# A change to a kernel

A Trainium2 kernel in raw Bass. Each change is traced through the code before it is run; then its result is given, and at the end why.

## The inputs

The reference program's inputs, by name, type and shape:

~~~text
x: float32 [16, 112, 256]
ctx_1024: float32 [16, 375, 256]
mask_Bx1xSxS2_ff1: float32 [16, 1, 112, 375]
g_xattn: float32 [2]
g_ffn: float32 [2]
L0_xattn_Wq: float32 [256, 1024]
L0_xattn_Wk: float32 [256, 1024]
L0_xattn_Wv: float32 [256, 1024]
L0_xattn_Wo: float32 [1024, 256]
L0_xattn_bo: float32 [256]
L0_ffn_w_gate: float32 [768, 256]
L0_ffn_w_up: float32 [768, 256]
L0_ffn_w_down: float32 [256, 768]
L1_xattn_wq_w: float32 [256, 256]
L1_xattn_wq_b: float32 [256]
L1_xattn_wk_w: float32 [256, 256]
L1_xattn_wk_b: float32 [256]
L1_xattn_wv_w: float32 [256, 256]
L1_xattn_wv_b: float32 [256]
L1_xattn_wo_w: float32 [256, 256]
L1_xattn_wo_b: float32 [256]
L1_ffn_norm_weight: float32 [256]
L1_ffn_router_w: float32 [8, 256]
L1_ffn_sw1: float32 [256, 1024]
L1_ffn_sb1: float32 [1024]
L1_ffn_sw2: float32 [1024, 256]
L1_ffn_sb2: float32 [256]
L1_ffn_ew1: float32 [8, 256, 1024]
L1_ffn_eb1: float32 [8, 1024]
L1_ffn_ew2: float32 [8, 1024, 256]
L1_ffn_eb2: float32 [8, 256]
~~~

## The kernel

This version passes the check below. Parts that the changes do not touch are left out, as marked.

~~~python
import concourse.bass as bass
from concourse import mybir
from contextlib import ExitStack
F32 = mybir.dt.float32
F16 = mybir.dt.float16
U32 = mybir.dt.uint32
I32 = mybir.dt.int32
ALU = mybir.AluOpType
ACT = mybir.ActivationFunctionType
AX = mybir.AxisListType
B, S, D, NC = 16, 112, 256, 375
T = B * S
KD = D // 128
NKV, KV = 3, 125
# ... lines 15 to 19 left out
OC0 = FF0 // 128
FF1 = 1024
# ... lines 22 to 33 stand in the diff
GW = TG * S
NP = H // 2
WS = 32.0
MAGIC = 12582912.0
QMAX = 32767.0
UQ = 65536.0
def wait(eng, sem, n):
    if not (isinstance(n, int) and n <= 0):
        eng.wait_ge(sem, n)
class Chain:
    def __init__(self, eng, sem):
        self.eng, self.sem, self.n = eng, sem, 0
# ... lines 46 to 49 left out
def make_allocators(nc, ctx):
    def sb(name, shape, dt=F32):
        return ctx.enter_context(nc.sbuf_tensor(name, shape, dt))
    def ps(name, shape, dt=F32):
        return ctx.enter_context(nc.psum_tensor(name, shape, dt))
    def sem(name):
        return ctx.enter_context(nc.semaphore(name))
# ... lines 57 to 65 left out
        sb, ps, sem = make_allocators(nc, ctx)
# ... lines 67 to 81 left out
def norm_phase(nc, tag, x_res, ident32, xh, xl, n_out=None, rms_w=None, quant=None, weights=((), 0), start=None,
               quantiser=None):
    with ExitStack() as ctx:
        sb, ps, sem = make_allocators(nc, ctx)
# ... lines 86 to 91 left out
        tmp = sb(f"{tag}_tmp", [S, B])
# ... lines 93 to 99 left out
        scaled, w_hi, w_lo, rms_in, tanh_done = (sem(f"{tag}_{n}") for n in (
            "scaled", "w_hi", "w_lo", "rms_in", "tanh_done"))
        chain, var_ready, std_ready = sem(f"{tag}_chain"), sem(f"{tag}_var_ready"), sem(f"{tag}_std_ready")
# ... lines 103 to 240 left out
def attention0_phase(nc, A, x_res, xh, xl, ident32, tanh_g, ctx16, start):
    SC = float(DH0) ** -0.5 / (WS * WS)
    PW = 384
    with ExitStack() as ctx:
        sb, ps, sem = make_allocators(nc, ctx)
# ... lines 246 to 256 left out
        gate = sb("a0_gate", [S, 1])
# ... lines 258 to 543 left out
        sb, ps, sem = make_allocators(nc, ctx)
# ... lines 545 to 552 left out
        gate = sb("f0_gate", [S, 1])
# ... lines 554 to 712 left out
class WeightQuantiser:
    NAMES = ("L0_ffn_w_up", "L0_ffn_w_gate", "L0_ffn_w_down")
    def __init__(self, nc, A, wup, wgt, wdn, ident32):
        self.nc, self.A, self.out, self.ident32 = nc, A, (wup, wgt, wdn), ident32
# ... lines 717 to 726 left out
         self.lo_done) = (sem(f"qw_{n}") for n in ("chain", "scales", "divided", "rounded", "whole", "ready",
                                                   "transposed", "hi_done", "lo_done"))
# ... lines 729 to 749 left out
        link = Chain(dve, self.chain)
# ... lines 751 to 779 left out
    def transpose(self, pe):
        for n, (m, k, c0, srcs) in enumerate(self.groups):
            pe.wait_ge(self.ready, m + 1)
            wait(pe, self.lo_done, n - 3)
            for i, s in enumerate(srcs):
                mm = self.nc.tensor.transpose(self.tp[:, n % 4, i * 128:(i + 1) * 128], self.q[:, s:s + 128],
# ... lines 786 to 793 left out
    def low(self, dve):
        for n, (m, k, c0, srcs) in enumerate(self.groups):
            w = 128 * len(srcs)
            dve.wait_ge(self.hi_done, n + 1)
# ... lines 798 to 804 stand in the diff
    HD = HG * DH1
    VW = DH1 + 1
    PW = 384
    with ExitStack() as ctx:
        sb, ps, sem = make_allocators(nc, ctx)
# ... lines 810 to 815 left out
        bias = sb("a1_bias", [128, 3, KD])
        bias_q = sb("a1_bias_q", [128, 2, KD])
        bo, bo_g = sb("a1_bo", [S, D]), sb("a1_bo_g", [S, D])
        gate = sb("a1_gate", [S, 1])
# ... lines 820 to 829 left out
        pt = sb("a1_pt", [KV, 2, 2, 2, NKV, 128], F16)
        nb = sb("a1_nb", [S, 2, 2])
# ... lines 832 to 838 stand in the diff
        ps_o = ps("a1_ps_o", [128, 512])
# ... lines 840 to 849 stand in the diff
        JOBS = [("K0", 1), ("K1", 1), ("OT", -1), ("W", -1), ("Q", 1), ("V0", 1), ("V1", 1), None]
# ... lines 851 to 863 left out
        def heads(p):
            base = 8 * (p // 4) + 4 * (p % 4 // 2) + p % 2
# ... lines 866 to 868 left out
        def _(sp):
            def load(b):
                if b >= 2:
                    sp.wait_ge(job_done, NUMBER["V1", b - 2] + 1)
                sp.dma_start(cx[:, b % 2, :, :, :].rearrange("p a k n -> p (a k n)"), ctx16[b]
                             ).then_inc(ctx_in[b % 2], 16)
                wait(sp, masked, NP * (b - 1))
                sp.dma_start(maskt[:, b % 2, :], A["mask"][b]).then_inc(mask_in[b % 2], 16)
# ... lines 877 to 885 stand in the diff
            for b in range(1, B):
# ... lines 887 to 1039 left out
                    probabilities_low(g - 1)
        @block.gpsimd
# ... lines 1042 to 1048 stand in the diff
            pool.wait_ge(own_made, 1)
            for r in range(4):
# ... lines 1051 to 1053 left out
            pool.wait_ge(bo_scaled, 1)
            for b in range(B):
                nc.gpsimd.tensor_tensor(x_res[:, b, :], x_res[:, b, :], bo_g[:], ALU.add).then_inc(bo_added, 1)
        @block.vector
        def _(dve):
# ... lines 1059 to 1120 left out
            nc.vector.tensor_scalar(bo_g[:], bo[:], tanh_g[0:S, 1:2], None, ALU.mult).then_inc(bo_scaled, 1)
# ... lines 1122 to 1125 left out
            for g in range(SLOTS):
                if g < G:
                    maxima(g)
                for name, b in slot_job(g):
# ... lines 1130 to 1149 stand in the diff
        idxf = sb("m_idxf", [S, B, 2])
        num_e, num_t = sb("m_num_e", [128, E]), sb("m_num_t", [128, MAXT])
# ... lines 1152 to 1191 stand in the diff
        block = ctx.enter_context(nc.Block())
        def source(c):
            return (E if c < 4 else c // 4 - 1), c % 4
        def place(part, c):
# ... lines 1196 to 1204 left out
        def scale_of(c):
            e, q = source(c)
            return nws[:, q:q + 1] if q < KD else WS
        @block.sync
# ... lines 1209 to 1233 stand in the diff
            nc.gpsimd.memset(before[:], 1.0).then_inc(numbered, 1)
            pool.wait_ge(numbered, 1)
            nc.gpsimd.affine_select(out=before[:], in_=before[:], compare_op=ALU.is_gt, fill=0.0, base=0,
                                    pattern=[[1, 128]], channel_multiplier=-1).then_inc(consts, 1)
            nc.gpsimd.memset(ones[:], 1.0).then_inc(consts, 1)
            nc.gpsimd.iota(num_e[:], pattern=[[1, E]], base=0, channel_multiplier=0,
                           allow_small_or_imprecise_dtypes=True).then_inc(consts, 1)
            nc.gpsimd.iota(num_t[:], pattern=[[1, MAXT]], base=0, channel_multiplier=0,
# ... lines 1242 to 1258 stand in the diff
                if g < 2:
                    pe.wait_ge(normed, TG * (g + 1))
                else:
                    pe.wait_ge(normed_act, TG * (g - 1))
                for k in range(KD):
                    j = g * KD + k
                    wait(pe, x_lo, j - 3)
                    for i in range(TG):
                        mm = nc.tensor.transpose(p2[:, j % 4, i * S:(i + 1) * S],
                                                 norm[:, g * TG + i, k * 128:(k + 1) * 128], ident32[0:S, 0:S])
                    mm.then_inc(x_transposed, 1)
            def route():
                pe.wait_ge(rw_ready, 1)
                pe.wait_ge(x_lo, NG * KD)
                for t in range(B):
                    tt, c = slice(t * S, (t + 1) * S), t * 2 * E
                    wide = [rw[:, k].rearrange("p a e -> p (a e)") for k in range(KD)]
                    nc.tensor.matmul(px[0:S, 0, c:c + 2 * E], xh[:, 0, tt], wide[0], start=True, stop=False)
                    for k in range(KD):
                        nc.tensor.matmul(px[0:S, 0, c:c + E], xl[:, k, tt], rw[:, k, 0, :], start=False, stop=False)
# ... lines 1279 to 1285 stand in the diff
                                          both[:].rearrange("p t e -> p (t e)"), start=True, stop=True)
                mm.then_inc(ranked, 1)
            def move_weights():
                pe.wait_ge(wts_ready, 1)
                pe.wait_ge(chain, COUNTED)
                for g in range(NG):
                    wait(pe, wt_lo, g - 1)
                    for i in range(TG):
# ... lines 1294 to 1299 stand in the diff
                if n == 0:
                    pe.wait_ge(w_lo, KD)
                wait(pe, relu_done, n - 1)
                jj = slice(j * 128, (j + 1) * 128)
                products(nc, p1[:, n % 2, 0:GW], [
                    (w1[0][k][:, SHARED, jj], w1[1][k][:, SHARED, jj], xh[:, k, g * GW:(g + 1) * GW],
                     xl[:, k, g * GW:(g + 1) * GW]) for k in range(KD)]).then_inc(up_done, 1)
            def second(n):
# ... lines 1308 to 1317 left out
                for i in range(TG):
                    ii, r = slice(i * S, (i + 1) * S), n % RING
                    for part, (a, b) in enumerate(((hh, 0), (hh, 1), (hl, 0))):
                        mm = nc.tensor.matmul(p2[0:S, i, 0:D], a[:, r, ii], w2[:, SHARED, j, b, :],
                                              start=(j == 0 and part == 0), stop=False)
                    if j == HC1 - 1:
                        for part, (a, b) in enumerate(((0, 0), (0, 1), (1, 0))):
                            mm = nc.tensor.matmul(p2[0:S, i, 0:D], wT[:, a, g * TG + i, :], b2[:, b], start=False,
# ... lines 1326 to 1332 left out
            for n in range(LAG, STEPS + LAG):
                if n < STEPS:
                    up(n)
                second(n - LAG)
                if n == RANK_AT:
# ... lines 1338 to 1343 stand in the diff
                act.wait_ge(arrived[c % LB], 16 * (c // LB + 1))
                if c >= NW - 4 + KD:
                    act.wait_ge(down_done, STEPS)
                elif c >= NW - 4:
                    act.wait_ge(up_done, STEPS)
                nc.scalar.activation(place(0, c), staged(c), ACT.Copy, scale=scale_of(c)).then_inc(w_hi, 1)
# ... lines 1350 to 1354 left out
            def hidden(n):
# ... lines 1356 to 1358 left out
                nc.scalar.activation(h32[:, n % 2, :], p1[:, n % 2, 0:GW], ACT.Relu, bias=b1[:, E, j:j + 1],
                                     scale=1.0 / WS).then_inc(relu_done, 1)
# ... lines 1361 to 1363 left out
            act.wait_ge(small_in, NSMALL)
            nc.scalar.activation(nws[:], nw[:], ACT.Copy, scale=WS).then_inc(nw_ready, 1)
            act.wait_ge(nw_ready, 1)
            for k in range(KD):
                nc.scalar.activation(rw[:, k, 0, :], rw32[:, k, :], ACT.Copy, scale=nws[:, k:k + 1]).then_inc(rw_hi, 1)
            split(0)
            act.wait_ge(var_ready, 1)
            nc.scalar.activation(small[:, 1, :], small[:, 0, :], ACT.Sqrt).then_inc(std_ready, 1)
# ... lines 1372 to 1378 stand in the diff
                nc.scalar.activation(norm[:, t, 0:D], norm[:, t, 0:D], ACT.Identity, bias=small[:, 7, t:t + 1],
                                     scale=small[:, 6, t:t + 1]).then_inc(normed_act, 1)
# ... lines 1381 to 1388 left out
            nc.scalar.activation(prob[:], lg[:], ACT.Exp, scale=-1.0 / WS).then_inc(exp_done, 1)
            hidden(2)
            split(3)
            for n in range(3, STEPS):
                hidden(n)
# ... lines 1394 to 1400 stand in the diff
                                             px[0:E, g % 2, 0:GW], ACT.Copy).then_inc(wt_hi, 1)
            for c in range(STEPS - 3, NW):
                split(c)
        @block.vector
        def _(dve):
            def split(c):
                dve.wait_ge(w_hi, c + 1)
                nc.vector.scalar_tensor_tensor(out=place(1, c), in0=staged(c), scalar=scale_of(c), in1=place(0, c),
                                               op0=ALU.mult, op1=ALU.subtract).then_inc(w_lo, 1)
            def low_x(g):
                for k in range(KD):
                    j = g * KD + k
                    dve.wait_ge(x_hi, j + 1)
                    nc.vector.tensor_tensor(xl[:, k, g * GW:(g + 1) * GW], p2[:, j % 4, 0:GW],
                                            xh[:, k, g * GW:(g + 1) * GW], ALU.subtract).then_inc(x_lo, 1)
            def low(n):
                dve.wait_ge(h_hi, n + 1)
# ... lines 1418 to 1428 stand in the diff
                    nc.vector.tensor_tensor(wT[0:E, 1, g * TG:(g + 1) * TG, :].rearrange("p t s -> p (t s)"),
                                            px[0:E, g % 2, 0:GW],
                                            wT[0:E, 0, g * TG:(g + 1) * TG, :].rearrange("p t s -> p (t s)"),
                                            ALU.subtract).then_inc(wt_lo, 1)
            stat = Chain(dve, stat_chain)
            link = Chain(dve, chain)
            bias = Chain(dve, bias_chain)
            var, std, rstd, var2, std2, r2, scale, shift = (small[:, i, :] for i in range(8))
# ... lines 1437 to 1458 left out
            reciprocal_root(var, std, rstd, 1)
            stat(nc.vector.tensor_tensor(tmp[:, :, 1], rstd, rstd, ALU.mult))
# ... lines 1461 to 1467 stand in the diff
            stat(nc.vector.tensor_tensor(scale, rstd, r2, ALU.mult))
            nc.vector.scalar_tensor_tensor(out=shift, in0=mv[:, :, 0], scalar=-1.0, in1=scale, op0=ALU.mult,
                                           op1=ALU.mult).then_inc(scale_ready, 1)
            dve.wait_ge(kept, 16 * B)
            for t in range(HALF):
                nc.vector.tensor_scalar(norm[:, t, 0:D], norm[:, t, 0:D], mv[:, t, 0:1], small[:, 6, t:t + 1],
                                        ALU.subtract, ALU.mult).then_inc(normed, 1)
# ... lines 1475 to 1496 left out
            for t in range(B):
                last = nc.vector.max_index(idx[:, t, :], top[:, t, :], prob[:, t, :])
# ... lines 1499 to 1505 stand in the diff
            link(nc.vector.tensor_tensor(den[:], top[:, :, 0], top[:, :, 1], ALU.add))
            nc.vector.tensor_tensor(both[:], hot[:, 0], hot[:, 1], ALU.add).then_inc(both_ready, 1)
            link(nc.vector.tensor_scalar(den[:], den[:], 1e-6, None, ALU.add))
# ... lines 1509 to 1522 stand in the diff
            nc.vector.tensor_copy(slot[:], px[0:S, 1, 0:B * E].rearrange("p (t e) -> p t e", t=B))
            src, turn = count[:], 0
            for step in (1, 2, 4, 8):
                dst = sums[:, turn]
# ... lines 1527 to 1533 stand in the diff
            link(nc.vector.tensor_scalar(tiles[:], tiles[:], MAGIC, None, ALU.add))
            link(nc.vector.tensor_scalar(tiles[:], tiles[:], -MAGIC, None, ALU.add))
# ... lines 1536 to 1548 left out
            split(6)
            move_low()
# ... lines 1551 to 1558 stand in the diff
                    low(n)
                for c in CHUNKS.get(n, ()):
# ... lines 1561 to 1612 stand in the diff
            experts = [pe.snap(pe.value_load(tile_expert[0:1, n:n + 1], min_val=0, max_val=8 ** PACK - 1))
                       for n in range(NPACK)]
            w1f = [[w1[part][k][:].rearrange("p e n -> p (e n)") for k in range(KD)] for part in range(2)]
# ... lines 1616 to 1620 left out
            def transpose(i):
                pe.wait_ge(xt_in[i % XR], 16 * (i // XR + 1))
                wait(pe, x_lo, i - 1)
                for k in range(KD):
                    mm = nc.tensor.transpose(px[:, i % 2, k * 128:(k + 1) * 128],
# ... lines 1626 to 1667 left out
        def _(act):
# ... lines 1669 to 1672 left out
            def relu(i, j):
# ... lines 1674 to 1677 left out
                nc.scalar.activation(h32[:, 2 * (i % 2) + c, (j % 4) * 128:(j % 4 + 1) * 128],
                                     p1[:, 2 * (i % 2) + c, (j % 4) * 128:(j % 4 + 1) * 128], ACT.Relu,
                                     bias=tile_b1[:, i, j:j + 1], scale=1.0 / WS).then_inc(relu_done, 1)
# ... lines 1681 to 1697 left out
        def _(dve):
            def split_x(i):
# ... lines 1700 to 1714 stand in the diff
                nc.vector.tensor_tensor(hl[:, i % HR, c * 512:(c + 1) * 512], h32[:, 2 * (i % 2) + c, :],
# ... lines 1716 to 1732 stand in the diff
                if 1 <= i <= MAXT:
                    low(i - 1, 1)
                if i > LAG:
                    result(i - LAG - 1)
                if i + 1 < MAXT:
# ... lines 1738 to 1782 stand in the diff
        "x": g["x"].reshape(T, D),
        "ctxT": g["ctx_1024"].reshape(B * NC, D).T.reshape(KD, 128, B * NC),
# ... lines 1785 to 1789 left out
    w1 = np.concatenate([g["L1_ffn_ew1"], g["L1_ffn_sw1"][None]]).reshape(E + 1, KD, 128, FF1)
    w2 = np.concatenate([g["L1_ffn_ew2"], g["L1_ffn_sw2"][None]]).reshape(E + 1, HC1, 128, D)
# ... lines 1792 to 1815 left out
~~~

## The check

Each version is built for the chip and then run in the instruction-level simulator with its race detector on. The run must end, and the outputs must be finite and agree with the reference within bounds. A version can fail by a data race, a semaphore race, a deadlock, NaN or inf, wrong values, a read of memory that it has not written, or a refusal by the build. The simulator fills memory that was never written with NaN and refuses most reads of bytes that still belong to an earlier tile.

## Change 1, to the kernel above

~~~diff
--- before.py
+++ after.py
@@ -22,12 +22,12 @@
 HC1 = FF1 // 128
 E = 8
 MAXT = (2 * T + E * 127) // 128
-ROW = D + 1 + E
 PACK = 7
 NPACK = (MAXT + PACK - 1) // PACK
 W1N, W2N = KD * FF1, HC1 * D
 WN = W1N + W2N
 CH, LB = 1024, 3
+XR = 3
 QBLK = 32
 TG = 4
 NG = B // TG
@@ -798,7 +798,7 @@
             self.nc.vector.scalar_tensor_tensor(out=self.out[m][:, 1, k, c0:c0 + w], in0=self.tp[:, n % 4, 0:w],
                                                 scalar=WS, in1=self.out[m][:, 0, k, c0:c0 + w], op0=ALU.mult,
                                                 op1=ALU.subtract).then_inc(self.lo_done, 1)
-def attention1_phase(nc, A, x_res, xh, xl, ident32, ident16, tanh_g, ctx16, xg, out, kept, cleared):
+def attention1_phase(nc, A, x_res, xh, xl, ident32, ident16, tanh_g, ctx16, out, kept):
     SC = float(DH1) ** -0.5 / (WS * WS)
     FILL = -1.0e9 / SC
     HG = 8
@@ -832,7 +832,6 @@
         rinv = sb("a1_rinv", [S, H])
         on = sb("a1_on", [S, D])
         pad = sb("a1_pad", [S, 1])
-        zeros = sb("a1_zeros", [128, ROW])
         oth, otl = sb("a1_oth", [128, KD, S], F16), sb("a1_otl", [128, KD, S], F16)
         ps_s = ps("a1_ps_s", [128, 2, 512])
         ps_t = ps("a1_ps_t", [128, 4, 512])
@@ -840,10 +839,10 @@
         ps_j = ps("a1_ps_j", [128, 512])
         names = ("small_in", "zeroed", "own_made", "scored", "masked", "max_ready", "exp_done", "p_transposed",
                  "pt_hi", "hi_taken", "pt_lo", "pv_done", "job_done", "q_masked", "job_hi", "job_lo", "o_ready",
-                 "chain", "bias_ready", "bo_scaled", "bo_added", "zeros_made")
+                 "chain", "bias_ready", "bo_scaled", "bo_added")
         (small_in, zeroed, own_made, scored, masked, max_ready, exp_done, p_transposed, pt_hi, hi_taken, pt_lo,
-         pv_done, job_done, q_masked, job_hi, job_lo, o_ready, chain, bias_ready, bo_scaled, bo_added,
-         zeros_made) = (sem(f"a1_{n}") for n in names)
+         pv_done, job_done, q_masked, job_hi, job_lo, o_ready, chain, bias_ready, bo_scaled,
+         bo_added) = (sem(f"a1_{n}") for n in names)
         ctx_in = [sem(f"a1_ctx_in{i}") for i in range(2)]
         mask_in = [sem(f"a1_mask_in{i}") for i in range(2)]
         FIRST = [("K0", 0), ("Q", 0), ("K1", 0), ("V0", 0), ("V1", 0)]
@@ -877,9 +876,6 @@
             sp.dma_start(bias_in[:], A["L1_qkv_bT"]).then_inc(small_in, 16)
             load(0)
             sp.dma_start(bo[:], A["L1_xattn_wo_b"].partition_broadcast(S)).then_inc(small_in, 16)
-            sp.wait_ge(zeros_made, 1)
-            sp.dma_start(xg.rearrange("(p r) d -> p r d", p=128),
-                         zeros[:].unsqueeze(1).to_broadcast([128, MAXT, ROW])).then_inc(cleared, 16)
             def keep(b):
                 sp.wait_ge(job_lo, NUMBER["W", b] + 1)
                 sp.dma_start(out[b], x_res[:, b, :]).then_inc(kept, 16)
@@ -1042,7 +1038,6 @@
         def _(pool):
             for buffer in (qh, ql, pt, p32, vl):
                 nc.gpsimd.memset(buffer[:], 0.0).then_inc(zeroed, 1)
-            nc.gpsimd.memset(zeros[:], 0.0).then_inc(zeros_made, 1)
             nc.gpsimd.memset(vh[:], 1.0).then_inc(zeroed, 1)
             nc.gpsimd.tensor_scalar(neg16[:], ident16[:], -1.0, 0.0, ALU.mult, ALU.add).then_inc(zeroed, 1)
             nc.gpsimd.memset(own[:], 0.0).then_inc(own_made, 1)
@@ -1130,20 +1125,23 @@
                     low(name, b)
                 if 0 <= g - 2 < G and (g - 2) % NP == NP - 1:
                     normalise((g - 2) // NP)
-def moe_front_phase(nc, A, x_full, xh, xl, ident32, tanh_g, w1, w2, tile_expert, tile_hot, tile_b1, xg, out, kept,
-                    cleared):
+def moe_front_phase(nc, A, x_all, xh, xl, ident32, tanh_g, w1, w2, tile_expert, tile_b1, pick, share, target, xt32,
+                    xt_in, rows, out, kept):
     LAG, RING = 3, 4
     NW = 4 * (E + 1)
     SHARED = E - 1
     with ExitStack() as ctx:
         sb, ps, sem = make_allocators(nc, ctx)
-        norm = x_full
+        norm = x_all[0:S]
+        where = norm[:].rearrange("p t d -> p (t d)").bitcast(F16)
+        at_row = where[:, 0:2 * B * 128].rearrange("p (n r) -> p n r", r=128)
+        at_tile = where[:, 2 * B * 128:2 * B * (128 + 3 * MAXT)].rearrange("p (n a m) -> p n a m", a=3, m=MAXT)
         stage = sb("m_stage", [128, LB, CH])
         stats, mv = sb("m_stats", [S, B, 6]), sb("m_mv", [S, B, 2])
         small = sb("m_small", [S, 8, B])
         nw, nws = sb("m_nw", [128, KD]), sb("m_nws", [128, KD])
         rw32, rw = sb("m_rw32", [128, KD, E]), sb("m_rw", [128, KD, 2, E], F16)
-        b2_32, b2 = sb("m_b2_32", [E + 1, D]), sb("m_b2", [E + 1, 2, D], F16)
+        b2 = sb("m_b2", [E + 1, 2, D], F16)
         wT = sb("m_wT", [E + 1, 2, B, S], F16)
         lg, prob = sb("m_lg", [S, B, E]), sb("m_prob", [S, B, E])
         top, idx = sb("m_top", [S, B, 8]), sb("m_idx", [S, B, 8], U32)
@@ -1152,40 +1150,47 @@
         den, rden = sb("m_den", [S, B]), sb("m_rden", [S, B])
         hot = sb("m_hot", [S, 2, B, E])
         both = sb("m_both", [S, B, E], F16)
-        share = sb("m_share", [S, 2, B])
+        part = sb("m_part", [S, 2, B])
+        part16 = sb("m_part16", [S, 2, 2, B], F16)
+        pos_tile, pos_row = sb("m_pos_tile", [S, 2, B]), sb("m_pos_row", [S, 2, B], F16)
+        token, lane = sb("m_token", [S, 2, B], F16), sb("m_lane", [S, 128], F16)
+        found_token, unfilled = sb("m_found_token", [128, MAXT]), sb("m_unfilled", [128, MAXT])
+        tile_hot = sb("m_tile_hot", [128, MAXT, E])
         wts, tmp = sb("m_wts", [S, B, E]), sb("m_tmp", [S, B, E])
         before, ones = sb("m_before", [S, 128], F16), sb("m_ones", [S, 128], F16)
         sums = sb("m_sums", [128, 2, B, E])
         count = sb("m_count", [128, B, E])
         tiles, ends, base = sb("m_tiles", [128, E]), sb("m_ends", [128, 2, E]), sb("m_base", [128, E])
         slot, pos = sb("m_slot", [S, B, E]), sb("m_pos", [S, 2, B])
-        slot_idx = sb("m_slot_idx", [S, 2, B], U32)
         tile_ex = sb("m_tile_ex", [128, MAXT])
         digit, packed = sb("m_digit", [1, MAXT]), sb("m_packed", [1, NPACK])
         b1 = sb("m_b1", [128, E + 1, HC1])
-        bsel = sb("m_bsel", [128, MAXT, E])
-        reach = bsel[:, :, 0:E - 1]
+        reach = sb("m_reach", [128, MAXT, E - 1])[:]
+        bsel = x_all[:].rearrange("p t d -> p (t d)")[:, XR * D:XR * D + MAXT * HC1 * E].rearrange(
+            "p (m j e) -> p m j e", j=HC1, e=E)
         gate = sb("m_gate", [S, 1])
         h32 = sb("m_h32", [128, 2, GW])
         hh, hl = sb("m_hh", [128, RING, GW], F16), sb("m_hl", [128, RING, GW], F16)
-        x_old = sb("m_x_old", [S, TG, D])
+        y = sb("m_y", [S, TG, D])
+        b2_32 = y[0:E + 1, 0, :]
         p1 = ps("m_p1", [128, 2, 512])
         p2 = ps("m_p2", [128, TG, 512])
         px = ps("m_px", [128, 2, 512])
         names = ("consts", "small_in", "stat_chain", "var_ready", "std_ready", "scale_ready", "normed", "normed_act",
                  "nw_ready", "rw_hi", "rw_ready", "x_transposed", "x_hi", "x_lo", "logits", "summed", "exp_done",
                  "chain", "both_ready", "ranked", "wts_ready", "wt_moved", "wt_hi", "wt_lo", "b2_hi", "b2_ready",
-                 "slots_ready", "numbered", "scattered", "w_hi", "w_lo", "up_done", "relu_done", "h_hi", "h_lo",
+                 "parts_ready", "rows_placed", "tiles_placed", "located", "index_ready", "rows_out", "tile_hot_ready", "bias_made",
+                 "numbered", "w_hi", "w_lo", "up_done", "relu_done", "h_hi", "h_lo",
                  "down_done", "bias_chain", "added", "gate_made", "stored")
         (consts, small_in, stat_chain, var_ready, std_ready, scale_ready, normed, normed_act, nw_ready, rw_hi,
          rw_ready, x_transposed, x_hi, x_lo, logits, summed, exp_done, chain, both_ready, ranked, wts_ready,
-         wt_moved, wt_hi, wt_lo, b2_hi, b2_ready, slots_ready, numbered, scattered, w_hi, w_lo, up_done, relu_done,
+         wt_moved, wt_hi, wt_lo, b2_hi, b2_ready, parts_ready, rows_placed, tiles_placed, located, index_ready,
+         rows_out, tile_hot_ready, bias_made, numbered, w_hi, w_lo, up_done, relu_done,
          h_hi, h_lo, down_done, bias_chain, added, gate_made, stored) = (sem(f"m_{n}") for n in names)
         arrived = [sem(f"m_w_in{i}") for i in range(LB)]
-        old_in = sem("m_old_in")
         NSMALL = 16 * 4
         STEPS = NG * HC1
-        RANK_AT, MOVE_AT, COUNTED = 5, 8, 14
+        RANK_AT, MOVE_AT, FIND_AT, COUNTED = 5, 8, 12, 14
         CHUNKS = {4: [4], 6: [5], 8: [6], STEPS: [29], STEPS + 1: [30], STEPS + 2: [31], STEPS + 3: [32, 33]}
         CHUNKS.update({n: [n - 3] for n in range(10, STEPS)})
         HALF = B // 2
@@ -1209,25 +1214,22 @@
         def _(sp):
             sp.dma_start(nw[:], A["norm_wT"]).then_inc(small_in, 16)
             sp.dma_start(rw32[:], A["router_wT"]).then_inc(small_in, 16)
-            sp.dma_start(b2_32[:], A["b2"]).then_inc(small_in, 16)
+            sp.dma_start(b2_32, A["b2"]).then_inc(small_in, 16)
             sp.dma_start(b1[:], A["b1T"]).then_inc(small_in, 16)
-            def load_old(g):
-                wait(sp, stored, 16 * g)
-                sp.dma_start(x_old[:], out[g * TG:(g + 1) * TG].rearrange("t p d -> p t d")).then_inc(old_in, 16)
-            def store_new(g):
-                sp.wait_ge(added, TG * (g + 1))
-                sp.dma_start(out[g * TG:(g + 1) * TG].rearrange("t p d -> p t d"), x_old[:]).then_inc(stored, 16)
+            def store_rows(g):
+                if g < NG // 2:
+                    sp.wait_ge(normed, TG * (g + 1))
+                else:
+                    sp.wait_ge(normed_act, TG * (g + 1 - NG // 2))
+                sp.dma_start(rows.rearrange("(t p) d -> p t d", p=S)[:, g * TG:(g + 1) * TG], norm[:, g * TG:(g + 1) * TG]
+                             ).then_inc(rows_out, 16)
             for c in range(NW):
+                if c in (3, 4):
+                    store_rows(2 * (c - 3))
+                    store_rows(2 * (c - 3) + 1)
                 wait(sp, w_lo, c - LB + 1)
                 e, q = source(c)
                 sp.dma_start(stage[:, c % LB, :], A["w"][e][:, q * CH:(q + 1) * CH]).then_inc(arrived[c % LB], 16)
-                if c == 6:
-                    sp.wait_ge(kept, 16 * B)
-                    load_old(0)
-                if c in (14, 22, 30):
-                    store_new((c - 14) // 8)
-                    load_old((c - 14) // 8 + 1)
-            store_new(NG - 1)
             sp.wait_ge(stored, 16 * NG)
         @block.gpsimd
         def _(pool):
@@ -1242,17 +1244,33 @@
                            allow_small_or_imprecise_dtypes=True).then_inc(consts, 1)
             nc.gpsimd.memset(wT[:, 1], 0.0).then_inc(consts, 1)
             nc.gpsimd.memset(wT[:, 0], 1.0).then_inc(consts, 1)
-            nc.gpsimd.iota(norm[:, :, D], pattern=[[S, B]], base=-T, channel_multiplier=1,
-                           allow_small_or_imprecise_dtypes=True).then_inc(numbered, 1)
-            pool.wait_ge(numbered, 2)
-            pool.wait_ge(cleared, 16)
-            pool.wait_ge(slots_ready, 1)
-            pool.wait_ge(wts_ready, 1)
-            for t in range(B):
-                for i in range(2):
-                    nc.gpsimd.indirect_dma_start(xg, bass.IndirectOffsetOnAxis(slot_idx[:, i, t:t + 1], 0),
-                                                 norm[:, t, :], None).then_inc(scattered, 16)
-            pool.wait_ge(scattered, 2 * B * 16)
+            nc.gpsimd.iota(token[:], pattern=[[0, 2], [S, B]], base=1, channel_multiplier=1,
+                           allow_small_or_imprecise_dtypes=True).then_inc(consts, 1)
+            nc.gpsimd.iota(lane[:], pattern=[[1, 128]], base=0, channel_multiplier=0,
+                           allow_small_or_imprecise_dtypes=True).then_inc(consts, 1)
+            pool.wait_ge(rows_out, 16 * NG)
+            pool.wait_ge(index_ready, 1)
+            pool.wait_ge(located, 1)
+            for i in range(XR):
+                nc.gpsimd.indirect_dma_start(xt32[:, i, :], None, rows,
+                                             bass.IndirectOffsetOnAxis(pick[:, i:i + 1], 0)).then_inc(xt_in[i], 16)
+            def add_shared(g):
+                pool.wait_ge(added, TG * (g + 1))
+                nc.gpsimd.dma_start(out[g * TG:(g + 1) * TG].rearrange("t p d -> p t d"), y[:], accum_op=ALU.add
+                                    ).then_inc(stored, 16)
+            pool.wait_ge(tile_hot_ready, 1)
+            nc.gpsimd.tensor_tensor(bsel, tile_hot[:].unsqueeze(2).to_broadcast([128, MAXT, HC1, E]),
+                                    b1[:, 0:E, :].rearrange("p e j -> p j e").unsqueeze(1).to_broadcast(
+                                        [128, MAXT, HC1, E]), ALU.mult).then_inc(bias_made, 1)
+            for i, half in enumerate((4, 2, 1)):
+                pool.wait_ge(bias_made, i + 1)
+                nc.gpsimd.tensor_tensor(bsel[:, :, :, 0:half] if half > 1 else tile_b1[:].unsqueeze(3),
+                                        bsel[:, :, :, 0:half], bsel[:, :, :, half:2 * half], ALU.add
+                                        ).then_inc(bias_made, 1)
+            for g in range(NG):
+                add_shared(g)
+            for i in range(XR):
+                pool.wait_ge(xt_in[i], 16)
         @block.tensor
         def _(pe):
             def transpose(g):
@@ -1279,7 +1297,7 @@
                     mm = nc.tensor.matmul(px[0:S, 0, c:c + 2 * E], xh[:, 1, tt], wide[1], start=False, stop=True)
                 mm.then_inc(logits, 1)
             def rank():
-                pe.wait_ge(consts, 6)
+                pe.wait_ge(consts, 8)
                 pe.wait_ge(both_ready, 1)
                 for i, m in enumerate((before, ones)):
                     mm = nc.tensor.matmul(px[:, 1, i * B * E:(i + 1) * B * E], m[:],
@@ -1294,6 +1312,15 @@
                         mm = nc.tensor.transpose(px[0:E, g % 2, i * S:(i + 1) * S], wts[:, g * TG + i, :],
                                                  ident32[0:S, 0:S])
                     mm.then_inc(wt_moved, 1)
+            def find():
+                pe.wait_ge(wt_lo, NG)
+                pe.wait_ge(tiles_placed, 3)
+                for n in range(2 * B):
+                    pe.wait_ge(rows_placed, n // B + 1)
+                    mm = nc.tensor.matmul(px[:, 1, 0:3 * MAXT], at_row[:, n, :],
+                                          at_tile[:, n].rearrange("p a m -> p (a m)"), start=(n == 0),
+                                          stop=(n == 2 * B - 1))
+                mm.then_inc(located, 1)
             def up(n):
                 g, j = divmod(n, HC1)
                 pe.wait_ge(x_lo, KD * (g + 1))
@@ -1338,6 +1365,8 @@
                     rank()
                 if n == MOVE_AT:
                     move_weights()
+                if n == FIND_AT:
+                    find()
         @block.scalar
         def _(act):
             def split(c):
@@ -1372,7 +1401,7 @@
             split(1)
             act.wait_ge(var_ready, 2)
             nc.scalar.activation(small[:, 4, :], small[:, 3, :], ACT.Sqrt).then_inc(std_ready, 1)
-            nc.scalar.activation(b2[:, 0], b2_32[:], ACT.Copy, scale=WS).then_inc(b2_hi, 1)
+            nc.scalar.activation(b2[:, 0], b2_32, ACT.Copy, scale=WS).then_inc(b2_hi, 1)
             act.wait_ge(scale_ready, 1)
             act.wait_ge(kept, 16 * B)
             for t in range(HALF, B):
@@ -1394,7 +1423,7 @@
                 for c in CHUNKS.get(n, ()):
                     split(c)
                 if n == MOVE_AT:
-                    act.wait_ge(consts, 6)
+                    act.wait_ge(consts, 8)
                     for g in range(NG):
                         act.wait_ge(wt_moved, g + 1)
                         nc.scalar.activation(wT[0:E, 0, g * TG:(g + 1) * TG, :].rearrange("p t s -> p (t s)"),
@@ -1418,11 +1447,10 @@
                 nc.vector.tensor_tensor(hl[:, n % RING, :], h32[:, n % 2, :], hh[:, n % RING, :], ALU.subtract
                                         ).then_inc(h_lo, 1)
             def add(g):
-                dve.wait_ge(old_in, 16 * (g + 1))
                 dve.wait_ge(down_done, g * HC1 + HC1)
+                wait(dve, stored, 16 * g)
                 for i in range(TG):
-                    nc.vector.scalar_tensor_tensor(out=x_old[:, i, :], in0=p2[0:S, i, 0:D], scalar=gate[:],
-                                                   in1=x_old[:, i, :], op0=ALU.mult, op1=ALU.add).then_inc(added, 1)
+                    nc.vector.tensor_scalar(y[:, i, :], p2[0:S, i, 0:D], gate[:], None, ALU.mult).then_inc(added, 1)
             def move_low():
                 for g in range(NG):
                     dve.wait_ge(wt_hi, g + 1)
@@ -1461,7 +1489,7 @@
             stat(nc.vector.tensor_tensor(tmp[:, :, 1], tmp[:, :, 1], mv[:, :, 1], ALU.mult))
             nc.vector.tensor_scalar(var2, tmp[:, :, 1], 1e-8, None, ALU.add).then_inc(var_ready, 1)
             dve.wait_ge(b2_hi, 1)
-            nc.vector.scalar_tensor_tensor(out=b2[:, 1], in0=b2_32[:], scalar=WS, in1=b2[:, 0], op0=ALU.mult,
+            nc.vector.scalar_tensor_tensor(out=b2[:, 1], in0=b2_32, scalar=WS, in1=b2[:, 0], op0=ALU.mult,
                                            op1=ALU.subtract).then_inc(b2_ready, 1)
             dve.wait_ge(var_ready, 2)
             reciprocal_root(var2, std2, r2, 2)
@@ -1499,7 +1527,7 @@
             link(last)
             low(3)
             link(nc.vector.tensor_copy(idxf[:], idx[:, :, 0:2]))
-            dve.wait_ge(consts, 6)
+            dve.wait_ge(consts, 8)
             for i in range(2):
                 nc.vector.tensor_tensor(hot[:, i], num_e[0:S].unsqueeze(1).to_broadcast([S, B, E]),
                                         idxf[:, :, i:i + 1].to_broadcast([S, B, E]), ALU.is_equal)
@@ -1509,14 +1537,14 @@
             link(nc.vector.reciprocal(rden[:], den[:]))
             low(4)
             split(4)
-            link(nc.vector.tensor_tensor(share[:], top[:, :, 0:2].rearrange("p t i -> p i t"),
+            link(nc.vector.tensor_tensor(part[:], top[:, :, 0:2].rearrange("p t i -> p i t"),
                                          rden[:].unsqueeze(1).to_broadcast([S, 2, B]), ALU.mult))
-            nc.vector.tensor_tensor(wts[:], hot[:, 0], share[:, 0].unsqueeze(2).to_broadcast([S, B, E]), ALU.mult)
-            link(nc.vector.tensor_tensor(tmp[:], hot[:, 1], share[:, 1].unsqueeze(2).to_broadcast([S, B, E]),
+            nc.vector.tensor_tensor(wts[:], hot[:, 0], part[:, 0].unsqueeze(2).to_broadcast([S, B, E]), ALU.mult)
+            link(nc.vector.tensor_tensor(tmp[:], hot[:, 1], part[:, 1].unsqueeze(2).to_broadcast([S, B, E]),
                                          ALU.mult))
-            link(nc.vector.tensor_tensor(wts[:], wts[:], tmp[:], ALU.add))
-            nc.vector.tensor_scalar(norm[:, :, D + 1:ROW], wts[:], tanh_g[0:S, 3:4], 1.0 / WS, ALU.mult, ALU.mult
-                                    ).then_inc(wts_ready, 1)
+            nc.vector.tensor_tensor(wts[:], wts[:], tmp[:], ALU.add).then_inc(wts_ready, 1)
+            link(nc.vector.tensor_copy(part16[:, 0], part[:]))
+            link(nc.vector.tensor_tensor(part16[:, 1], part[:], part16[:, 0], ALU.subtract))
             low(5)
             dve.wait_ge(ranked, 1)
             link(nc.vector.tensor_copy(count[:], px[:, 1, B * E:2 * B * E].rearrange("p (t e) -> p t e", t=B)))
@@ -1527,7 +1555,7 @@
                 nc.vector.tensor_copy(dst[:, 0:step], src[:, 0:step])
                 link(nc.vector.tensor_tensor(dst[:, step:], src[:, step:], src[:, 0:B - step], ALU.add))
                 src, turn = dst, 1 - turn
-            assert link.n == COUNTED + 3
+            assert link.n == COUNTED + 4
             low(6)
             split(5)
             link(nc.vector.tensor_scalar(tiles[:], src[:, B - 1], 63.5, 1.0 / 128.0, ALU.add, ALU.mult))
@@ -1551,8 +1579,25 @@
             for i in range(2):
                 link(nc.vector.tensor_tensor(tmp[:], hot[:, i], slot[:], ALU.mult))
                 link(nc.vector.tensor_reduce(pos[:, i], tmp[:], AX.X, ALU.add))
-            nc.vector.tensor_copy(slot_idx[:], pos[:]).then_inc(slots_ready, 1)
+            link(nc.vector.tensor_scalar(pos_tile[:], pos[:], -63.5, 1.0 / 128.0, ALU.add, ALU.mult))
+            link(nc.vector.tensor_scalar(pos_tile[:], pos_tile[:], MAGIC, None, ALU.add))
+            link(nc.vector.tensor_scalar(pos_tile[:], pos_tile[:], -MAGIC, None, ALU.add))
+            nc.vector.scalar_tensor_tensor(out=pos_row[:], in0=pos_tile[:], scalar=-128.0, in1=pos[:], op0=ALU.mult,
+                                           op1=ALU.add).then_inc(parts_ready, 1)
             low(9)
+            dve.wait_ge(rows_out, 16 * NG)
+            dve.wait_ge(x_transposed, NG * KD)
+            dve.wait_ge(parts_ready, 1)
+            link(nc.vector.tensor_tensor(at_tile[:, :, 0], num_t[0:S].unsqueeze(1).to_broadcast([S, 2 * B, MAXT]),
+                                         pos_tile[:].rearrange("p i t -> p (i t)").unsqueeze(2).to_broadcast(
+                                             [S, 2 * B, MAXT]), ALU.is_equal))
+            for a, value in ((1, part16[:, 0]), (2, part16[:, 1]), (0, token[:])):
+                nc.vector.tensor_tensor(at_tile[:, :, a], at_tile[:, :, 0], value.rearrange("p i t -> p (i t)").unsqueeze(
+                    2).to_broadcast([S, 2 * B, MAXT]), ALU.mult).then_inc(tiles_placed, 1)
+            for i in range(2):
+                nc.vector.tensor_tensor(at_row[:, i * B:(i + 1) * B, :], lane[:].unsqueeze(1).to_broadcast([S, B, 128]),
+                                        pos_row[:, i, :].unsqueeze(2).to_broadcast([S, B, 128]), ALU.is_equal
+                                        ).then_inc(rows_placed, 1)
             dve.wait_ge(gate_made, 1)
             for n in range(10, STEPS + LAG + 1):
                 if n < STEPS:
@@ -1561,52 +1606,50 @@
                     split(c)
                 if n % HC1 == LAG and n > LAG:
                     add(n // HC1 - 1)
-                if n == 12:
+                if n == 11:
                     bias(nc.vector.tensor_tensor(reach, num_t[:].unsqueeze(2).to_broadcast([128, MAXT, E - 1]),
                                                  run[:, 0:E - 1].unsqueeze(1).to_broadcast([128, MAXT, E - 1]),
                                                  ALU.is_ge))
                     bias(nc.vector.tensor_reduce(tile_ex[:], reach, AX.X, ALU.add))
-                if n == 13:
+                    nc.vector.tensor_tensor(tile_hot[:], num_e[:].unsqueeze(1).to_broadcast([128, MAXT, E]),
+                                            tile_ex[:].unsqueeze(2).to_broadcast([128, MAXT, E]), ALU.is_equal
+                                            ).then_inc(tile_hot_ready, 1)
+                if n == FIND_AT + 1:
+                    dve.wait_ge(located, 1)
+                    bias(nc.vector.tensor_copy(found_token[:], px[:, 1, 0:MAXT]))
+                    bias(nc.vector.tensor_copy(share[:], px[:, 1, MAXT:2 * MAXT]))
+                    nc.vector.tensor_scalar(pick[:], found_token[:], -1.0, 0.0, ALU.add, ALU.max).then_inc(index_ready, 1)
+                    bias(nc.vector.tensor_tensor(share[:], share[:], px[:, 1, 2 * MAXT:3 * MAXT], ALU.add))
+                    nc.vector.tensor_scalar(share[:], share[:], tanh_g[:, 3:4], 1.0 / WS, ALU.mult, ALU.mult)
+                    bias(nc.vector.tensor_scalar(unfilled[:], found_token[:], 0.0, float(T + 1), ALU.is_equal, ALU.mult))
+                    nc.vector.scalar_tensor_tensor(out=target[:], in0=found_token[:], scalar=-1.0, in1=unfilled[:],
+                                                   op0=ALU.add, op1=ALU.add)
+                if n == FIND_AT + 2:
                     bias(nc.vector.tensor_tensor(digit[:], digit[:], tile_ex[0:1, :], ALU.mult))
                     bias(nc.vector.tensor_reduce(packed[:], digit[:].rearrange("p (a b) -> p a b", b=PACK), AX.X,
                                                  ALU.add))
                     nc.vector.tensor_copy(tile_expert[:], packed[:])
-                    bias(nc.vector.tensor_tensor(tile_hot[:], num_e[:].unsqueeze(1).to_broadcast([128, MAXT, E]),
-                                                 tile_ex[:].unsqueeze(2).to_broadcast([128, MAXT, E]), ALU.is_equal))
-                if 14 <= n < 14 + HC1:
-                    bias(nc.vector.tensor_tensor(bsel[:], tile_hot[:],
-                                                 b1[:, 0:E, n - 14].unsqueeze(1).to_broadcast([128, MAXT, E]),
-                                                 ALU.mult))
-                    bias(nc.vector.tensor_reduce(tile_b1[:, :, n - 14], bsel[:], AX.X, ALU.add))
             for c in range(NW - 2, NW):
                 split(c)
-def routed_experts_phase(nc, w1, w2, tile_expert, tile_hot, tile_b1, xg, out, ident32):
-    XR, HR, YR = 3, 3, 3
+def routed_experts_phase(nc, w1, w2, tile_expert, tile_b1, pick, share, target, xt32, xt_in, rows, out, ident32):
+    HR, YR = 3, 3
     LAG = 2
     with ExitStack() as ctx:
         sb, ps, sem = make_allocators(nc, ctx)
-        xt32 = sb("e_xt32", [128, XR, ROW])
         xth, xtl = sb("e_xth", [128, 2, D], F16), sb("e_xtl", [128, 2, D], F16)
         h32 = sb("e_h32", [128, 4, 512])
         hh, hl = sb("e_hh", [128, HR, FF1], F16), sb("e_hl", [128, HR, FF1], F16)
         y, half = sb("e_y", [128, YR, D]), sb("e_half", [128, 2, D])
-        picked = sb("e_picked", [128, 2, E])
-        share, target = sb("e_share", [128, MAXT, 1]), sb("e_target", [128, MAXT, 1], U32)
         px = ps("e_px", [128, 2, 512])
         p1 = ps("e_p1", [128, 4, 512])
         p2 = ps("e_p2", [128, 2, 512])
         names = ("x_transposed", "x_hi", "x_lo", "up_done", "relu_done", "h_hi", "h_lo", "down_done", "half_ready",
-                 "y_ready", "y_out", "row_parts", "row_read")
-        (x_transposed, x_hi, x_lo, up_done, relu_done, h_hi, h_lo, down_done, half_ready, y_ready, y_out,
-         row_parts, row_read) = (sem(f"e_{n}") for n in names)
-        xt_in = [sem(f"e_xt_in{i}") for i in range(XR)]
+                 "y_ready", "y_out")
+        (x_transposed, x_hi, x_lo, up_done, relu_done, h_hi, h_lo, down_done, half_ready, y_ready,
+         y_out) = (sem(f"e_{n}") for n in names)
         block = ctx.enter_context(nc.Block())
         @block.sync
         def _(sp):
-            for i in range(MAXT):
-                wait(sp, x_transposed, i - XR + 1)
-                wait(sp, row_read, i - XR + 1)
-                sp.dma_start(xt32[:, i % XR, :], xg[i * 128:(i + 1) * 128, :]).then_inc(xt_in[i % XR], 16)
             sp.wait_ge(y_out, 16 * MAXT)
         @block.tensor
         def _(pe):
@@ -1700,15 +1743,6 @@
                 dve.wait_ge(x_hi, i + 1)
                 nc.vector.tensor_tensor(xtl[:, i % 2, :], px[:, i % 2, 0:D], xth[:, i % 2, :], ALU.subtract
                                         ).then_inc(x_lo, 1)
-            def read_row(i):
-                row, r = xt32[:, i % XR, :], i % 2
-                dve.wait_ge(xt_in[i % XR], 16 * (i // XR + 1))
-                wait(dve, row_read, i - 1)
-                nc.vector.tensor_tensor(picked[:, r, :], row[:, D + 1:ROW], tile_hot[:, i, :], ALU.mult
-                                        ).then_inc(row_parts, 1)
-                nc.vector.tensor_scalar(target[:, i, :], row[:, D:D + 1], float(T), None, ALU.add)
-                dve.wait_ge(row_parts, i + 1)
-                nc.vector.tensor_reduce(share[:, i, :], picked[:, r, :], AX.X, ALU.add).then_inc(row_read, 1)
             def low(i, c):
                 dve.wait_ge(h_hi, 2 * i + c + 1)
                 wait(dve, down_done, i - HR + 1)
@@ -1716,17 +1750,15 @@
                                         hh[:, i % HR, c * 512:(c + 1) * 512], ALU.subtract).then_inc(h_lo, 1)
             def low_half(i):
                 dve.wait_ge(down_done, i + 1)
-                dve.wait_ge(row_read, i + 1)
                 wait(dve, y_ready, i - 1)
-                nc.vector.tensor_scalar(half[:, i % 2, :], p2[:, i % 2, D:2 * D], share[:, i, :], None, ALU.mult
+                nc.vector.tensor_scalar(half[:, i % 2, :], p2[:, i % 2, D:2 * D], share[:, i:i + 1], None, ALU.mult
                                         ).then_inc(half_ready, 1)
             def result(i):
                 dve.wait_ge(half_ready, i + 1)
                 wait(dve, y_out, 16 * (i - YR + 1))
-                nc.vector.scalar_tensor_tensor(out=y[:, i % YR, :], in0=p2[:, i % 2, 0:D], scalar=share[:, i, :],
+                nc.vector.scalar_tensor_tensor(out=y[:, i % YR, :], in0=p2[:, i % 2, 0:D], scalar=share[:, i:i + 1],
                                                in1=half[:, i % 2, :], op0=ALU.mult, op1=ALU.add).then_inc(y_ready, 1)
             split_x(0)
-            read_row(0)
             for i in range(MAXT + LAG + 1):
                 if i > LAG:
                     low_half(i - LAG - 1)
@@ -1738,45 +1770,54 @@
                     split_x(i + 1)
                 if i < MAXT:
                     low(i, 0)
-                if i + 1 < MAXT:
-                    read_row(i + 1)
         @block.gpsimd
         def _(pool):
+            def gather(i):
+                pool.wait_ge(x_transposed, i - XR + 1)
+                nc.gpsimd.indirect_dma_start(xt32[:, i % XR, :], None, rows,
+                                             bass.IndirectOffsetOnAxis(pick[:, i:i + 1], 0)).then_inc(xt_in[i % XR], 16)
+            for i in range(XR, XR + LAG):
+                gather(i)
             for i in range(MAXT):
+                if i + XR + LAG < MAXT:
+                    gather(i + XR + LAG)
                 pool.wait_ge(y_ready, i + 1)
                 wait(pool, y_out, 16 * i)
                 nc.gpsimd.indirect_dma_start(out.rearrange("t p d -> (t p) d"),
-                                             bass.IndirectOffsetOnAxis(target[:, i, :], 0), y[:, i % YR, :], None,
+                                             bass.IndirectOffsetOnAxis(target[:, i:i + 1], 0), y[:, i % YR, :], None,
                                              bounds_check=T - 1, oob_is_err=False, compute_op=ALU.add
                                              ).then_inc(y_out, 16)
-def moe_phase(nc, A, x_full, xh, xl, ident32, tanh_g, xg, out, kept, cleared):
+def moe_phase(nc, A, x_all, xh, xl, ident32, tanh_g, rows, out, kept):
     with ExitStack() as ctx:
         sb, ps, sem = make_allocators(nc, ctx)
-        tile_hot = sb("tile_hot", [128, MAXT, E])
         tile_expert = sb("tile_expert", [1, NPACK], I32)
         tile_b1 = sb("tile_b1", [128, MAXT, HC1])
+        pick, target = sb("tile_pick", [128, MAXT], U32), sb("tile_target", [128, MAXT], U32)
+        share = sb("tile_share", [128, MAXT])
+        xt32 = x_all[:, 0:XR, :]
+        xt_in = [sem(f"tile_x_in{i}") for i in range(XR)]
         w1 = [[sb(f"w1{part}{k}", [128, E, FF1], F16) for k in range(KD)] for part in ("h", "l")]
         w2 = sb("w2", [128, E, HC1, 2, D], F16)
-        moe_front_phase(nc, A, x_full, xh, xl, ident32, tanh_g, w1, w2, tile_expert, tile_hot, tile_b1, xg, out, kept,
-                        cleared)
-        routed_experts_phase(nc, w1, w2, tile_expert, tile_hot, tile_b1, xg, out, ident32)
+        moe_front_phase(nc, A, x_all, xh, xl, ident32, tanh_g, w1, w2, tile_expert, tile_b1, pick, share, target, xt32,
+                        xt_in, rows, out, kept)
+        routed_experts_phase(nc, w1, w2, tile_expert, tile_b1, pick, share, target, xt32, xt_in, rows, out, ident32)
 def program(nc, A, out):
     with ExitStack() as ctx:
         sb, ps, sem = make_allocators(nc, ctx)
-        x_full = sb("x_res", [S, B, ROW])
-        x_res = x_full[:, :, 0:D]
+        x_all = sb("x_res", [128, B, D])
+        x_res = x_all[0:S]
         ident32, ident16 = sb("ident32", [128, 128]), sb("ident16", [128, 128], F16)
         gates, tanh_g = sb("gates", [128, 4]), sb("tanh_g", [128, 4])
         xh, xl = sb("xh", [128, KD, T], F16), sb("xl", [128, KD, T], F16)
-        xg = nc.dram_tensor("slots_in", (MAXT * 128, ROW), F32, kind="Internal").ap()
+        rows = nc.dram_tensor("normed_rows", (T, D), F32, kind="Internal").ap()
         ctx16 = nc.dram_tensor("ctx16", (B, 128, 2 * KD * NC), F16, kind="Internal").ap()
-        x_in, g_in, kept, cleared = sem("x_in"), sem("g_in"), sem("kept"), sem("cleared")
+        x_in, g_in, kept = sem("x_in"), sem("g_in"), sem("kept")
         setup_phase(nc, A, x_res, ident32, ident16, gates, x_in, g_in)
         attention0_phase(nc, A, x_res, xh, xl, ident32, tanh_g, ctx16, (x_in, g_in, gates, tanh_g))
         feed_forward0_phase(nc, A, x_res, xh, xl, ident32, tanh_g)
-        attention1_phase(nc, A, x_res, xh, xl, ident32, ident16, tanh_g, ctx16, xg, out, kept, cleared)
+        attention1_phase(nc, A, x_res, xh, xl, ident32, ident16, tanh_g, ctx16, out, kept)
         clear_semaphores(nc)
-        moe_phase(nc, A, x_full, xh, xl, ident32, tanh_g, xg, out, kept, cleared)
+        moe_phase(nc, A, x_all, xh, xl, ident32, tanh_g, rows, out, kept)
 def lay_out(inputs, np):
     g = {k: np.ascontiguousarray(v) for k, v in inputs.items()}
     a = {
~~~

### Trace

1. Hunks in order.
- Constants: `ROW` goes, `XR = 3` becomes global.
- `attention1_phase`: `zeros`, `zeros_made`, `cleared` and the `xg` clearing DMA go.
- `moe_front_phase` buffers: `norm = x_all[0:S]`. `at_row` and `at_tile` are F16 views of `norm`, `bsel` is a view of `x_all`, `b2_32 = y[0:E + 1, 0, :]`. New tiles and semaphores; `FIND_AT = 12`.
- SP: `store_rows` replaces `load_old` and `store_new`.
- Pool: two iotas on `consts`, three gathers into `xt32`, the `bsel` product and tree, `add_shared`.
- PE: `consts` 6 becomes 8, `find()` writes `px[:, 1, 0:3 * MAXT]`.
- ACT: `consts` 8.
- DVE: `add` writes `y`; `part`, `part16`, `pos_tile`, `pos_row`, `at_tile`, `at_row`, `pick`, `share`, `target`.
- `routed_experts_phase`: `read_row` goes, Pool gathers.
- `moe_phase`, `program`: `x_all` is [128, B, D], DRAM `rows`.

2. Sizes. T = 1792, MAXT = 4600 // 128 = 35, HC1 = 8, NG = 4, STEPS = 32. A row of `x_all` is 4096 fp32, 16384 bytes. `at_row` is F16 0:4096, bytes 0 to 8191. `at_tile` is F16 4096 to 32 × 233 = 7456, bytes 8192 to 14911. `xt32` is fp32 0:768, bytes 0 to 3071. `bsel` is fp32 768 to 768 + 2240 = 3008, bytes 3072 to 12031. All fit, and `bsel` overlaps both `at_row` and `at_tile`.

3. Are the aliased bytes ordered? DVE writes `at_tile` after `rows_out` 64 and `x_transposed` 8, so the stores and transposes of `norm` are complete. Pool waits `rows_out` 64, `index_ready` 1 and `located` 1 before the gathers and the `bsel` product, and `located` rides on the last matmul of `find`. The Trainium skill page "PSUM — Partial Sum Buffer" states that matmuls complete in program order, so all 32 reads precede those writes. The `bsel` tree waits `bias_made` 1, 2, 3. `store_rows` waits `normed` 4, 8 and `normed_act` 4, 8, matching HALF = 8.

4. `consts`. The old wait of 6 covered `before`, `ones`, `num_e`, `num_t` and two `wT` memsets. Two iotas make 8. `token` is F16 with largest value 1 + 15 × 112 + 111 = 1792, below 2048, so it is exact.

5. Chain count. The old assertion was COUNTED + 3 = 17. The link on the `wts` add goes (−1), two `part16` links come (+2): 18 = COUNTED + 4, as asserted. PE's `wait_ge(chain, COUNTED)`: the old order had `wts` add at 14, `count` 15... resolved as follows: after `count` come four step links, so `count` was 13 and the first step link 14. It becomes `count` 14. Link 14 now covers the `count` copy only, not the unlinked `tensor_copy(slot[:], px[0:S, 1, 0:B * E]...)` issued after it.

6. Does that uncovered read meet a write? `move_weights` waits `wts_ready` 1 and `chain` 14, then transposes into `px[0:E, g % 2, ...]`. For g = 0 the bank is 0. For g = 1 the bank is 1, `wait(pe, wt_lo, 0)` is skipped, and columns 0:448 of partitions 0:8 are written. The `slot` copy reads bank 1, columns 0:128, partitions 0:112. In the old code, link 14 was the step-1 add, issued after the `slot` copy and so covering it. Now the wait is met when the `count` copy completes, and the `slot` copy is the next DVE instruction.

7. Can another printed wait order the two? `wts_ready` is now incremented earlier still, before the `part16` links. PE reaches `move_weights` at n = 8, after `up(8)` and `second(5)`. `up(8)` waits `relu_done` 7, and `x_lo`. `second(5)` needs the `hl` of step 5, written by `low(5)`; its waits are in lines left out. `low(5)` is issued before `dve.wait_ge(ranked, 1)`, so `h_lo` 6 precedes the `slot` copy. `hidden(6)`, which gives `relu_done` 7, has its waits left out; `h32` has two slots, so step 6 needs at most the reader of step 4, `low(4)`, also earlier. ACT's `split(4)` at n = 4 depends on `arrived[1]`, which SP issues after `w_lo` 2, also earlier. The first DVE increments after the `slot` copy are chain 15, then `low(6)` and `split(5)`. `low(6)` gives `h_lo` 7, needed by `second(6)` at n = 9, after `move_weights`, or by `hidden(8)`, whose `relu_done` 9 PE waits for only in `up(10)`. `split(5)` on DVE gives `w_lo` 6, which PE does not wait for here: `up` waits `w_lo` KD = 2. No printed line orders PE's write to bank 1 after the `slot` read. The bytes overlap, and the bank and quadrant 0 are shared between TensorE and VectorE, which the same PSUM page names a collision.

8. Check of the count in step 5. Links from the `count` copy to the assertion: `count` plus steps 1, 2, 4, 8 make five. Old: 17 − 4 = 13 for `count`, first step 14. New: 18 − 4 = 14 for `count`. The assertion was moved while `COUNTED` stayed 14, so the build accepts it, and the wait now falls one instruction short of the `slot` copy.

9. `find`. It waits `wt_lo` 4, so DVE's reads of `px` in `move_low` are done, and those follow `wt_hi`. Output is 105 fp32 columns in one bank, operands both F16 on 112 partitions, `start` on n = 0 only. DVE reads after `located`; each instruction takes one PSUM input.

10. The `at_tile` loop. Plane 0 is linked; a = 1 and 2 read it, a = 0 then rewrites it in place with no wait between. That is a write after read on the in-order DVE queue; how the detector treats it is not printed.

11. `y`. `add(0)` at n = 11 overwrites `b2_32`. DVE's own read is earlier and followed `b2_hi` 1, which closes ACT's read. `add(g)` waits `stored` 16g, and `add_shared(g)` waits `added` 4(g + 1), so one accumulate is in flight. Deadlock? `add(1)` at n = 19 needs `stored` 16, which needs Pool past `index_ready` (n = 13) and `tile_hot_ready` (n = 11), both earlier. SP at c = 3, 4 waits only on the norms.

12. Routed phase. `gather(3)` waits `x_transposed` 1, slot 0. In the loop, trip 0 issues `gather(5)` after `x_transposed` 3, trip 29 issues `gather(34)` after 32. `xt_in[i % 3]` continues from 16, so tile 3 waits 32 and tile 34 waits 192. Unfilled rows get `pick` 0 and `target` 1792, dropped by `bounds_check=T - 1`.

13. Weighing. The read of `px[0:S, 1, 0:128]` by the `slot` copy and PE's transpose into `px[0:E, 1, ...]` have no ordering on any schedule, and they are met before `find` and the gathers. The in-place rewrite of step 10 comes later and is only possible. The run is expected to stop on a data race in PSUM bank 1.

Verdict before the run: it fails with a data race (chance of passing: 10 in 100).

### Result

The version failed with a data race.

~~~text
PsumBankConflict: PSUM bank conflict (core 0): PE WRITE(m_px) and the earlier DVE READ(m_px) both use PSUM bank 7, partitions 0-31, and nothing orders them: the earlier instruction is DVE instruction #2458 and engine PE is only synchronized with DVE instructions through #2457.
Prior Instruction I-24970 : DVE TensorCopy wait:S[m_chain]>=14 out=[dt.float32@m_slot_set:[[128, 112], [1, 128]]] in=[dt.float32@m_px_set+512:[[1024, 112], [1, 128]]] 
Current Instruction I-23801 :  PE Matmult out=[dt.float32@m_px_set+512:[[1024, 8], [1, 112]]] in=[dt.float32@ident32_set:[[128, 112], [1, 112]], dt.float32@m_wts_set+32:[[128, 112], [1, 8]]] start_tensor_calc=True stop_tensor_calc=True is_transpose=True tile_size=(128, 32) tile_position=(0, 0) 
~~~

## Trying a fix

Steps 5 to 8 already found this. `DVE TensorCopy`, instruction #2458, is the `slot` copy; its own wait for `m_chain` 14 confirms the count. PE's wait at `COUNTED` reaches only #2457. It must cover link 15, the step-1 add, so `COUNTED` becomes 15 and the assertion's offset 3.

~~~diff
--- before.py
+++ after.py
@@ -1191,5 +1191,5 @@
         NSMALL = 16 * 4
         STEPS = NG * HC1
-        RANK_AT, MOVE_AT, FIND_AT, COUNTED = 5, 8, 12, 14
+        RANK_AT, MOVE_AT, FIND_AT, COUNTED = 5, 8, 12, 15
         CHUNKS = {4: [4], 6: [5], 8: [6], STEPS: [29], STEPS + 1: [30], STEPS + 2: [31], STEPS + 3: [32, 33]}
         CHUNKS.update({n: [n - 3] for n in range(10, STEPS)})
@@ -1556,5 +1556,5 @@
                 link(nc.vector.tensor_tensor(dst[:, step:], src[:, step:], src[:, 0:B - step], ALU.add))
                 src, turn = dst, 1 - turn
-            assert link.n == COUNTED + 4
+            assert link.n == COUNTED + 3
             low(6)
             split(5)
~~~

Link 15 is issued on DVE after the `slot` copy, so its increment restores the order that the kernel had before the change. No cycle appears: that add needs only `ranked`, given at n = 5, while PE waits at n = 8. The assertion still sees 18. The remaining risks are a use of `COUNTED` in a left-out line and a later fault in the aliased views or the gathers, which the run had not yet reached. Chance of passing: 82 in 100.

The patched version passed the check.

The pass confirms that the patch cures the race; the patched version was not run on a chip. The change stays whole, and PE waits for one add beyond the read, as before the change. The forecast's "needs only `ranked`" is false: `low(5)` and the earlier links come first on DVE. They need nothing that PE issues after its wait at n = 8. The same run allays the forecast's fear of left-out uses of `COUNTED`, under this check alone.

## Why change 1 failed

Two engines on one PSUM bank and quadrant need a semaphore between them, as the message and the Trainium skill page "PSUM — Partial Sum Buffer" say. Before the change, the wait at `COUNTED` gave that order because the add it counted follows the unlinked read. On a chip (not run), accesses that overlap in time can raise `PSUM_COLLISION` and give wrong reads; a PE write that lands before the read puts transposed weights into `slot`.

The trace in hindsight. Steps 5, 6 and 8 decided it, with the right pair. Step 5 first wrote "`wts` add at 14, `count` 15"; the old values are 12 and 13, and the step corrected `count` itself. Step 11 says SP at c = 3, 4 waits only on the norms; that holds for `store_rows`, but SP also waits `w_lo` 1 and 2 there before the weight loads. This does not touch the verdict. The trace's "bank 1" is `px[:, 1]`, which the message calls bank 7. Step 7 rested on left-out waits in `second` and `hidden`; the message confirms that nothing later on DVE held PE back. The in-place rewrite of `at_tile[:, :, 0]` in step 10 also stands in the patched version, so the checker accepts it; that settles nothing about the chip.

To carry over. When a change adds or removes `link` calls ahead of a hard-coded chain count, recount which instruction that value now marks and confirm it still follows any unlinked read it used to cover. An edited offset in the assertion with the constant unchanged is one sign of such a shift.
